# A change to a kernel

A Trainium2 kernel in raw Bass. Each change is traced through the code before it is run; then its result is given, and at the end why.

## The inputs

From the reference program:

~~~python
kernel_name = 'mk_gnn_preln_d4_gnn_r32_810f37'
~~~

The reference program's inputs, by name, type and shape:

~~~text
x: float32 [3125, 16]
src: int32 [103125]
dst: int32 [103125]
edge_attr_16: float32 [103125, 16]
L0_gnn_W1: float32 [16, 64]
L0_gnn_b1: float32 [64]
L0_gnn_W2: float32 [64, 64]
L0_gnn_b2: float32 [64]
L0_gnn_W3: float32 [64, 16]
L0_gnn_b3: float32 [16]
L1_gnn_pre_w1: float32 [16, 256]
L1_gnn_pre_b1: float32 [256]
L1_gnn_pre_w2: float32 [256, 256]
L1_gnn_pre_b2: float32 [256]
L1_gnn_conv_w: float32 [256, 256]
L1_gnn_conv_b: float32 [256]
L1_gnn_post_w1: float32 [512, 256]
L1_gnn_post_b1: float32 [256]
L1_gnn_post_w2: float32 [256, 16]
L1_gnn_post_b2: float32 [16]
L3_gnn_W_msg: float32 [16, 256]
L3_gnn_b_msg: float32 [256]
L3_gnn_W_attn: float32 [16, 256]
L3_gnn_b_attn: float32 [256]
~~~

## The kernel

This version passes the check below. Parts that the changes do not touch are left out, as marked.

~~~python
from contextlib import ExitStack
import concourse.bass as bass
from concourse import mybir
F32 = mybir.dt.float32
BF16 = mybir.dt.bfloat16
I32 = mybir.dt.int32
ALU = mybir.AluOpType
ACT = mybir.ActivationFunctionType
X = mybir.AxisListType.X
P = 128
NODES = 3125
EDGES = 103125
F = 16
TILES = -(-NODES // P)
NPAD = TILES * P
EPAD = -(-EDGES // P) * P
HID0 = 64
HID1 = 256
LN_EPS = 1e-5
W = 16
STRIPS = -(-(NODES + 1) // W)
COLS = STRIPS * W
GROUP = 2 * P
GROUPS = EPAD // GROUP
PAIRS = GROUPS + STRIPS - 1
RUNS = 2
HOTS = 5
BODY = 8 * HOTS
# ... lines 29 to 31 left out
PAIR_TILES = -(-TURNS * BODY // P)
QW = TILES * W
HALFQ = QW // 2
BANKS = 8
CHUNKS = 7
CW = COLS // CHUNKS
SLOTS = 4
GSTEPS = -(-(EPAD + (SLOTS - 1) * (NODES + 1)) // (SLOTS * P))
GTOTAL = GSTEPS * P
BG = 5
BLK = BG * SLOTS
BLOCKS = GSTEPS // BG
TURN = 4
TURNS_IN_CHUNK = 4
CH = F * F
ROW = 3 * CH
KE = 2 * F
# ... lines 49 to 57 stand in the diff
    def __init__(self, eng, sem):
        self.eng, self.sem, self.n = eng, sem, 0
    def add(self, ins):
        ins.then_inc(self.sem, 1)
        self.n += 1
    def then(self, ins):
        self.add(ins)
        self.wait_all()
    def wait_all(self):
        self.eng.wait_ge(self.sem, self.n)
def bc(ap, axis, n):
    shape = list(ap.shape)
    shape.insert(axis, n)
    return ap.unsqueeze(axis).broadcast_to(shape)
def program(nc, io, out):
    with ExitStack() as ctx:
        def sem(name):
            return ctx.enter_context(nc.semaphore(name))
        def dram(name, shape, dt):
            return nc.dram_tensor(name, shape, dt, kind="Internal").ap()
        keep = {
            "last_row": ctx.enter_context(nc.sbuf_tensor("last_row", [P, TILES], I32)),
            "x": ctx.enter_context(nc.sbuf_tensor("x_sb", [P, TILES, F], F32)),
            "ident": ctx.enter_context(nc.sbuf_tensor("ident", [P, P], F32)),
            "ones": ctx.enter_context(nc.sbuf_tensor("ones", [P, P], F32)),
# ... lines 83 to 97 left out
        with ExitStack() as graph:
            keep["edges"] = graph.enter_context(nc.sbuf_tensor("edges", [P, TILES, COLS + W], BF16))
            keep["deg"] = graph.enter_context(nc.sbuf_tensor("deg", [P, 3, TILES], F32))
            keep["indeg"] = graph.enter_context(nc.sbuf_tensor("indeg", [P, TILES], F32))
            keep["missing"] = graph.enter_context(nc.sbuf_tensor("missing", [P, GORDER, SLOTS], BF16))
            build_edges(nc, io, keep, d, sem)
            degrees(nc, io, keep, d, sem)
            with nc.sbuf_tensor("start", [P, GORDER], I32) as keep["start"]:
                with ExitStack() as fetching:
                    fetch = Fetch(nc, fetching, io, keep, d, sem)
# ... lines 108 to 114 stand in the diff
def build_edges(nc, io, keep, d, sem):
    ident, ones, edges = keep["ident"], keep["ones"], keep["edges"]
    with ExitStack() as ctx:
        def sb(name, shape, dt=F32):
            return ctx.enter_context(nc.sbuf_tensor(name, shape, dt))
# ... lines 120 to 128 left out
        with ExitStack() as prep:
            def tb(name, shape, dt=F32):
                return prep.enter_context(nc.sbuf_tensor(name, shape, dt))
# ... lines 132 to 153 left out
            tr = prep.enter_context(nc.psum_tensor("tr", [P, PAIR_TILES, 4, P], F32))
# ... lines 155 to 263 left out
        acc = ctx.enter_context(nc.psum_tensor("acc", [P, BANKS, 512], F32))
# ... lines 265 to 314 left out
def degrees(nc, io, keep, d, sem):
    ident, ones, edges, deg, indeg = (keep[n] for n in ("ident", "ones", "edges", "deg", "indeg"))
    with ExitStack() as ctx:
        def sb(name, shape, dt=F32):
            return ctx.enter_context(nc.sbuf_tensor(name, shape, dt))
# ... lines 320 to 323 left out
        turned = ctx.enter_context(nc.psum_tensor("turned", [P, TILES], F32))
        g_ready, g_sum, g_row, g_turn, g_raw, g_sqrt, g_dve, g_x = (
            sem(n) for n in ("g_ready", "g_sum", "g_row", "g_turn", "g_raw", "g_sqrt", "g_dve", "g_x"))
        with nc.Block() as block:
            @block.sync
            def _(sp):
                sp.dma_start(keep["x"][:, :, :], io["x"].rearrange("(t p) f -> p t f", p=P)).then_inc(g_x, 16)
                sp.wait_ge(g_x, 16)
            @block.tensor
            def _(pe):
                pe.wait_ge(g_ready, 1)
                times_edges(pe, nc, sums, [lambda k: ones_b[:, :]], edges, g_sum)
                pe.wait_ge(g_row, CHUNKS + 1)
                for t in range(TILES):
                    ins = nc.tensor.matmul(turned[:, t:t + 1], colsum[0:1, t * P:(t + 1) * P], ones[0:1, 0:1],
                                           start=True, stop=True)
                ins.then_inc(g_turn, 1)
            @block.vector
            def _(dve):
# ... lines 343 to 354 left out
                v.add(nc.vector.reciprocal(deg[:, 0, :], raw[:, 0, :]))
                v.then(nc.vector.reciprocal(deg[:, 2, :], raw[:, 1, :]))
            @block.scalar
            def _(act):
                act.wait_ge(g_raw, 1)
# ... lines 360 to 394 stand in the diff
        def sb(name, shape, dt=F32):
            return ctx.enter_context(nc.sbuf_tensor(name, shape, dt))
        upto, before = sb("upto", [P, P]), sb("before", [P, P])
        laneI, lane = sb("q_laneI", [P, 256], I32), sb("q_lane", [P, 256], BF16)
        numberI, number = sb("numberI", [P, GSTEPS], I32), sb("number", [P, GSTEPS])
# ... lines 400 to 403 left out
        total, cum, gend = sb("q_total", [P, TILES]), sb("q_cum", [P, TILES]), sb("gend", [P, TILES])
        hi, hiI, lo, off = (sb("q_hi", [P, TILES]), sb("q_hiI", [P, TILES], I32), sb("q_lo", [P, TILES]),
# ... lines 406 to 411 left out
        small = ctx.enter_context(nc.psum_tensor("q_small", [P, 2, TILES], F32))
# ... lines 413 to 513 left out
def layer_norm(dve, v, x, h, mean, cen, need_sqrt, sqrt_done, count):
# ... lines 515 to 518 left out
    v.then(dve.tensor_reduce(mean[:, :], h[:, :, :], X, ALU.add))
    dve.tensor_scalar(mean[:, :], mean[:, :], 1.0 / F, LN_EPS, ALU.mult, ALU.add).then_inc(need_sqrt, 1)
    dve.wait_ge(sqrt_done, count)
    v.then(dve.reciprocal(mean[:, :], mean[:, :]))
    v.then(dve.tensor_tensor(h[:, :, :], cen[:, :, :], bc(mean[:, :], 2, F), ALU.mult))
    v.then(dve.tensor_scalar(h[:, :, :], h[:, :, :], 0.0, None, ALU.max))
def split3(dve, v, value, rest, parts):
# ... lines 526 to 532 stand in the diff
        for g, lhs in enumerate(groups):
            for k in range(TILES):
                ins = nc.tensor.matmul(out[:, bass.ds(n, 1), 0:CW], lhs(k), edges[:, k, bass.ds(n * CW, CW)],
# ... lines 536 to 684 stand in the diff
    ident, edges, x = keep["ident"], keep["edges"], keep["x"]
    PART = 5
# ... lines 687 to 692 stand in the diff
        h, cen, mean = sb("h1", [P, TILES, F]), sb("cen1", [P, TILES, F]), sb("mean1", [P, TILES])
        w1, w2, wc = sb("pre_w1", [F, HID1]), sb("pre_w2", [P, 2, HID1]), sb("conv_w", [P, 2, HID1])
        b1, b2, bconv = sb("pre_b1", [P, 2]), sb("pre_b2", [P, 2]), sb("conv_b", [P, HID1])
        hT, a1T, h2T = sb("hT", [F, PN]), sb("a1T", [P, 2, PN]), sb("h2T_part", [P, 2, PN])
        m, rest = sb("m", [P, PART, HID1]), sb("m_rest", [P, PART, HID1])
# ... lines 698 to 705 stand in the diff
                sp.dma_start(w1[:, :], io["L1_gnn_pre_w1"]).then_inc(n_w, 16)
                sp.dma_start(w2[:, :, :], io["L1_gnn_pre_w2"].rearrange("(k p) n -> p k n", p=P)).then_inc(n_w, 16)
                sp.dma_start(wc[:, :, :], io["L1_gnn_conv_w"].rearrange("(k p) n -> p k n", p=P)).then_inc(n_w, 16)
                sp.dma_start(b1[:, :], io["L1_gnn_pre_b1"]).then_inc(n_w, 16)
                sp.dma_start(b2[:, :], io["L1_gnn_pre_b2"]).then_inc(n_w, 16)
                sp.dma_start(bconv[:, :], io["L1_gnn_conv_b"].rearrange("(a n) -> a n", a=1).broadcast_to([P, HID1])
                             ).then_inc(n_w, 16)
                for c in range(ROUNDS):
                    sp.wait_ge(n_h2T, 2 * (c + 1))
                    sp.dma_start(d["h2T"][:, :, c * PN:(c + 1) * PN].rearrange("k p n -> p k n"), h2T[:, :, :]
                                 ).then_inc(n_dh, 16)
                    sp.wait_ge(n_split, c + 1)
# ... lines 718 to 733 stand in the diff
                pe.wait_ge(n_h, 1)
                for c in range(ROUNDS):
                    if c:
                        pe.wait_ge(n_h2T, 2 * c)
                    for t in range(PART):
                        ins = nc.tensor.transpose(high[0:F, t // 4, (t % 4) * P:(t % 4 + 1) * P],
                                                  h[:, c * PART + t, :], ident[:, :])
# ... lines 741 to 790 left out
            def _(dve):
# ... lines 792 to 799 left out
                for c in range(ROUNDS):
# ... lines 801 to 807 left out
                    nc.vector.tensor_scalar(m[:, :, :], m[:, :, :], 0.0, None, ALU.max).then_inc(n_read, 1)
                    dve.wait_ge(n_read, c + 1)
                    if c:
                        dve.wait_ge(n_dm, 32 * c)
                    v.then(nc.vector.tensor_copy(parts[:, :, 0, :], m[:, :, :]))
                    v.then(nc.vector.tensor_tensor(rest[:, :, :], m[:, :, :], parts[:, :, 0, :], ALU.subtract))
# ... lines 814 to 820 stand in the diff
    with ExitStack() as ctx:
        def sb(name, shape, dt=F32):
            return ctx.enter_context(nc.sbuf_tensor(name, shape, dt))
        parts = sb("msg_parts", [P, 2, TILES, 3, P], BF16)
        stage = sb("agg_stage", [P, CW])
        got = [sb(f"got_order{v}", [P, TURN, SLOTS, KE]) for v in range(2)]
        efT = [sb(f"efT{v}", [SLOTS * KE, TURN, P]) for v in range(2)]
        rowsum, raw = keep["indeg"], deg[:, 1, :]
        acc = ctx.enter_context(nc.psum_tensor("acc1", [P, CHUNKS, 512], F32))
        tr = ctx.enter_context(nc.psum_tensor("tr1", [SLOTS * KE, TURN, P], F32))
        m_load = [sem("m_load0"), sem("m_load1")]
        m_store, m_sum, m_evac, m_dve, m_raw, m_sqrt = (sem("m_" + n) for n in "store sum evac dve raw sqrt".split())
# ... lines 833 to 838 stand in the diff
                do(n + f * CHUNKS)
        def gathered(eng, j, r):
            eng.wait_ge(u_load[r % 2], (j * 2 + (r // 2 + 1)) * 16)
# ... lines 842 to 849 stand in the diff
                load(0, 0)
                load(1, 1)
                def chunk(f, j):
                    for r in range(TURNS_IN_CHUNK):
                        turn = j * TURNS_IN_CHUNK + r
                        sp.wait_ge(y_evac, turn + 1)
                        if r < TURNS_IN_CHUNK - 2 or not isinstance(j, int) or j < 2 * CHUNKS - 1:
                            sp.wait_ge(y_copied, turn + 1)
                            load(turn + 2, r % 2)
                        groups = bass.ds(j * (TURNS_IN_CHUNK * TURN) + r * TURN, TURN)
                        sp.dma_start(d["ef_order"][:, groups, :], efT[r % 2][:, :, :]).then_inc(u_stored[r % 2], 16)
# ... lines 861 to 867 stand in the diff
                    chunk(1, n + CHUNKS)
                chunk(1, 2 * CHUNKS - 1)
# ... lines 870 to 875 stand in the diff
                    if f:
                        pe.wait_ge(m_evac, j - f * CHUNKS + 1)
# ... lines 878 to 890 stand in the diff
                                        tr[:, g, :], got[r % 2][:, g, :, :].rearrange("p c k -> p (c k)"), ident[:, :])
                                turned.then_inc(y_turned, 1)
                                r += 1
# ... lines 894 to 900 stand in the diff
                    later = not isinstance(j, int) or j > 0
                    for r in range(TURNS_IN_CHUNK):
                        act.wait_ge(y_turned, j * TURNS_IN_CHUNK + (r + 1))
                        if r >= 2 or later:
                            act.wait_ge(u_stored[r % 2], (j * 2 + r // 2) * 16)
                        nc.scalar.copy(efT[r % 2][:, :, :], tr[:, :, :]).then_inc(y_evac, 1)
# ... lines 907 to 917 left out
            def _(dve):
                def chunk(j):
                    for r in range(TURNS_IN_CHUNK):
# ... lines 921 to 928 left out
                        turn = j * TURNS_IN_CHUNK + r
# ... lines 930 to 944 left out
    ident, x = keep["ident"], keep["x"]
    with ExitStack() as ctx:
        def sb(name, shape, dt=F32):
            return ctx.enter_context(nc.sbuf_tensor(name, shape, dt))
        w1, w2 = sb("post_w1", [P, 4, HID1]), sb("post_w2", [P, 2, F])
        b1, b2 = sb("post_b1", [P, 2]), sb("post_b2", [F, 1])
# ... lines 951 to 1015 left out
            def _(dve):
                nc.vector.memset(oT[:, COLS:NPAD], 0.0).then_inc(p_tail, 1)
                dve.wait_ge(p_x, 1)
                v = Line(dve, p_dve)
                v.then(nc.vector.tensor_tensor(x[:, :, :], x[:, :, :],
                                               xps[:, :].rearrange("p (t f) -> p t f", f=F), ALU.add))
def layer2(nc, io, keep, d, sem):
    ident, ones, edges, deg, x = (keep[n] for n in ("ident", "ones", "edges", "deg", "x"))
    with ExitStack() as ctx:
        def sb(name, shape, dt=F32):
            return ctx.enter_context(nc.sbuf_tensor(name, shape, dt))
        parts = sb("parts2", [P, TILES, P], BF16)
        h, cen, mean = sb("h_2", [P, TILES, F]), sb("cen2", [P, TILES, F]), sb("mean2", [P, TILES])
        agg = sb("agg2", [3 * F, NPAD])
        sel = sb("sel2", [3 * F, F])
        blank = sb("blank", [1, 2 * CH])
        acc = ctx.enter_context(nc.psum_tensor("acc2", [P, CHUNKS, 512], F32))
        small = ctx.enter_context(nc.psum_tensor("small2", [P, TILES * F], F32))
        r_sel, r_dve, r_sq, r_sqd, r_parts, r_agg, r_evac, r_small, r_h, r_st, r_blank = (
            sem("r_" + s) for s in "sel dve sq sqd parts agg evac small h st blank".split())
        with nc.Block() as block:
# ... lines 1037 to 1047 left out
            def _(pool):
                nc.gpsimd.memset(blank[:, :], 0.0).then_inc(r_blank, 1)
                pool.wait_ge(r_blank, 1)
                nc.gpsimd.memset(blank[:, 0:2 * CH].rearrange("p (i a o) -> p i a o", a=2, o=F)[:, :, 0, :], 1.0
                                 ).then_inc(r_blank, 1)
# ... lines 1053 to 1063 left out
            def _(act):
                for n in range(2):
                    act.wait_ge(r_sq, n + 1)
                    nc.scalar.activation(mean[:, :], mean[:, :], ACT.Sqrt).then_inc(r_sqd, 1)
                    if n == 0:
                        for c in range(CHUNKS):
                            act.wait_ge(r_agg, c + 1)
                            nc.scalar.copy(agg[:, c * CW:(c + 1) * CW], acc[0:3 * F, c, 0:CW]).then_inc(r_evac, 1)
            @block.vector
            def _(dve):
                v = Line(dve, r_dve)
                v.add(nc.vector.memset(parts[:, :, :], 0.0))
# ... lines 1076 to 1082 stand in the diff
                                               bc(deg[:, 2, :], 2, F), ALU.mult))
                v.then(nc.vector.tensor_tensor(x[:, :, :], x[:, :, :], h[:, :, :], ALU.add))
                layer_norm(dve, v, x, h, mean, cen, r_sq, r_sqd, 2)
                nc.vector.tensor_copy(cen[:, :, :], h[:, :, :]).then_inc(r_h, 1)
class Steps:
    def __init__(self, eng, sem):
        self.eng, self.sem, self.n = eng, sem, 0
    def add(self, ins):
        ins.then_inc(self.sem, 1)
        self.n += 1
        return self.n
    def wait(self, n):
        self.eng.wait_ge(self.sem, n)
    def then(self, ins):
        self.wait(self.add(ins))
# ... lines 1098 to 1101 left out
def attention(nc, io, keep, d, sem, out):
    ident, ones, x = keep["ident"], keep["ones"], keep["x"]
    with ExitStack() as ctx:
        def sb(name, shape, dt=F32, c=ctx):
            return c.enter_context(nc.sbuf_tensor(name, shape, dt))
# ... lines 1107 to 1116 left out
        def sb(name, shape, dt=F32):
            return ctx.enter_context(nc.sbuf_tensor(name, shape, dt))
# ... lines 1119 to 1123 left out
        before, this, after = (ids[:, n, :] for n in range(3))
        with nc.Block() as block:
            @block.sync
            def _(sp):
                for n in range(3):
                    sp.dma_start(ids[:, n, :], d["node_wide"][n:n + GTOTAL].rearrange("(p j) -> p j", p=P)
                                 ).then_inc(k_load, 16)
                sp.wait_ge(k_load, 48)
            @block.gpsimd
            def _(pool):
                nc.gpsimd.iota(headI[:, :], [[1, 1]], base=-1, channel_multiplier=GSTEPS).then_inc(k_head, 1)
# ... lines 1135 to 1160 left out
    src, ident = keep["src"], keep["ident"]
# ... lines 1162 to 1173 left out
        def sb(name, shape, dt=F32):
            return ctx.enter_context(nc.sbuf_tensor(name, shape, dt))
# ... lines 1176 to 1185 left out
        pairs = sb("pairs", [P, BG, 2 * F, F])
# ... lines 1187 to 1247 left out
                def gather(u, b, copies):
                    pool.wait_ge(a_gix[u], copies)
                    pool.sem_inc(a_go, 1)
                    for s in range(BLK):
                        nc.gpsimd.indirect_dma_start(
                            out=hs[u][:, s, :], out_offset=None, in_=d["h_table"],
                            in_offset=bass.IndirectOffsetOnAxis(ap=gix[u][:, s:s + 1], axis=0)).then_inc(a_gather[u], 16)
# ... lines 1255 to 1289 left out
                    def add(g):
                        if before is not None:
                            summed(u, before, g)
# ... lines 1293 to 1526 left out
    ident, ones = keep["ident"], keep["ones"]
    with ExitStack() as ctx:
        def sb(name, shape, dt=F32):
            return ctx.enter_context(nc.sbuf_tensor(name, shape, dt))
# ... lines 1531 to 1534 left out
        cols = sb("cols", [P, 12, P])
        sh = sb("sh", [P, 2, P])
        tmp = sb("mtmp", [P, 2, 4, P])
        acc = sb("macc", [P, 2, 2, P])
# ... lines 1539 to 1574 left out
            def _(act):
                for n in range(2):
                    act.wait_ge(j_in, n + 1)
                    nc.scalar.activation(tmp[:, :, 2 * n:2 * n + 2, :], tmp[:, :, 2 * n:2 * n + 2, :], ACT.Exp
                                         ).then_inc(j_exp, 1)
# ... lines 1580 to 1634 left out
    ROUNDS = TILES // PART
    full = NODES // P
    with ExitStack() as ctx:
        def sb(name, shape, dt=F32):
            return ctx.enter_context(nc.sbuf_tensor(name, shape, dt))
# ... lines 1640 to 1652 left out
            def _(sp):
                sp.wait_ge(z_dve, ROUNDS)
                sp.dma_start(out[0:full * P, :].rearrange("(t p) f -> p t f", p=P), x[:, 0:full, :]).then_inc(z_out, 16)
                sp.dma_start(out[full * P:NODES, :], x[0:NODES - full * P, full, :]).then_inc(z_out, 16)
                sp.wait_ge(z_out, 32)
# ... lines 1658 to 1718 left out
    io = {k[3:]: nc.dram_tensor(k, v.shape, mb.dt.from_np(v.dtype), kind="ExternalInput").ap()
          for k, v in arrays.items()}
# ... lines 1721 to 1723 left out
~~~

## The check

Each version is built for the chip and then run in the instruction-level simulator with its race detector on. The run must end, and the outputs must be finite and agree with the reference within bounds. A version can fail by a data race, a semaphore race, a deadlock, NaN or inf, wrong values, a read of memory that it has not written, or a refusal by the build. The simulator fills memory that was never written with NaN and refuses most reads of bytes that still belong to an earlier tile.

## Change 1, to the kernel above

~~~diff
--- before.py
+++ after.py
@@ -49,9 +49,15 @@
 SPARE = NPAD - 1
 GORDER = 2 * CHUNKS * TURNS_IN_CHUNK * TURN
 BIG = 1e30
-FETCH0 = GORDER // TURN // 2 - 5
+TURNS_ALL = GORDER // TURN
+FETCH0, FETCH1 = 23, 38
+FRONT = (CHUNKS + 1) // 2
+BACK = CHUNKS - FRONT
+FRONT_TILES = FRONT * CW // P
 FAR = 1 << 20
 assert EPAD % GROUP == 0 and COLS % CHUNKS == 0 and GSTEPS % BG == 0 and BLOCKS % 2 == 0
+assert FRONT_TILES * P == FRONT * CW and BACK * CW < (TILES - FRONT_TILES) * P <= FRONT * CW
+assert (TURNS_ALL - FETCH1) * TURN % (W // 2) == 0 and (TURNS_ALL - FETCH1) * TURN <= TILES * W // 2
 assert GORDER >= GSTEPS and GSTEPS <= 256 and (2 * CHUNKS) * (COLS // (2 * CHUNKS)) == COLS
 assert PAIR_TILES * P >= TURNS * BODY and QW <= 512 and 2 * HALFQ <= 512
 class Line:
@@ -108,7 +114,7 @@
                     edge_groups(nc, io, keep, d, sem)
                     layer0(nc, io, keep, d, sem, fetch)
                     layer1_nodes(nc, io, keep, d, sem, fetch)
-            layer1_sum(nc, io, keep, d, sem)
+            layer1_sum(nc, io, keep, d, sem, fetch)
             layer1_post(nc, io, keep, d, sem)
             layer2(nc, io, keep, d, sem)
         attention(nc, io, keep, d, sem, out)
@@ -360,35 +366,38 @@
                 nc.scalar.activation(raw[:, :, :], raw[:, :, :], ACT.Sqrt).then_inc(g_sqrt, 1)
                 act.wait_ge(g_sqrt, 1)
 class Fetch:
-    PAIRS = GORDER // TURN // 2
+    ROOMS = 3
     def __init__(self, nc, ctx, io, keep, d, sem):
         self.nc, self.edge_rows, self.start, self.edges_order = nc, io["edge_rows"], keep["start"], d["edges_order"]
-        self.ix = [ctx.enter_context(nc.sbuf_tensor(f"ix{v}", [P, TURN], I32)) for v in range(2)]
-        self.got = [ctx.enter_context(nc.sbuf_tensor(f"got{v}", [P, TURN, SLOTS * KE], F32)) for v in range(2)]
-        self.gathered = [sem("y_gather0"), sem("y_gather1")]
-        self.stored = [sem("y_stored0"), sem("y_stored1")]
-        self.y_idx, self.y_go = sem("y_idx"), sem("y_go")
-    def gather(self, pool, i, v):
-        nc = self.nc
-        nc.gpsimd.tensor_copy(self.ix[v][:, :], self.start[:, bass.ds(i * (2 * TURN) + v * TURN, TURN)]
-                              ).then_inc(self.y_idx, 1)
-        pool.wait_ge(self.y_idx, i * 2 + (v + 1))
-        pool.sem_inc(self.y_go, 1)
+        self.got = [ctx.enter_context(nc.sbuf_tensor(f"got{v}", [P, TURN, SLOTS * KE], F32)) for v in range(self.ROOMS)]
+        self.gathered = [sem(f"y_gather{v}") for v in range(self.ROOMS)]
+        self.stored = [sem(f"y_stored{v}") for v in range(self.ROOMS)]
+        self.kept = sem("y_kept")
+    def index(self, g):
+        return self.start[:, g:g + 1]
+    def gather(self, pool, turn, index, got):
+        v = turn % self.ROOMS
+        self.wait_room(pool, v, turn)
         for g in range(TURN):
-            nc.gpsimd.indirect_dma_start(
-                out=self.got[v][:, g, :], out_offset=None, in_=self.edge_rows,
-                in_offset=bass.IndirectOffsetOnAxis(ap=self.ix[v][:, g:g + 1], axis=0)).then_inc(self.gathered[v], 16)
-    def gather_again(self, pool, i, v):
-        pool.wait_ge(self.gathered[v], i * (16 * TURN))
-        pool.wait_ge(self.stored[v], i * 16)
-        self.gather(pool, i, v)
-    def store(self, sp, i, v):
-        sp.wait_ge(self.gathered[v], i * (16 * TURN) + 16 * TURN)
-        sp.dma_start(self.edges_order[bass.ds(i * (2 * P) + v * P, P), :],
-                     self.got[v][:, :, :].rearrange("p g n -> p (g n)")).then_inc(self.stored[v], 16)
-    def wait_stored(self, sp, pairs):
-        for v in range(2):
-            sp.wait_ge(self.stored[v], 16 * pairs)
+            self.nc.gpsimd.indirect_dma_start(
+                out=got[v][:, g, :], out_offset=None, in_=self.edge_rows,
+                in_offset=bass.IndirectOffsetOnAxis(ap=index(turn * TURN + g), axis=0)).then_inc(self.gathered[v], 16)
+    def store(self, eng, turn, got):
+        v = turn % self.ROOMS
+        eng.wait_ge(self.gathered[v], 16 * TURN * (turn // self.ROOMS + 1))
+        if turn > FETCH1:
+            eng.wait_ge(self.kept, 16 * (turn - FETCH1))
+        eng.dma_start(self.edges_order[turn * P:(turn + 1) * P, :], got[v][:, :, :].rearrange("p g n -> p (g n)")
+                      ).then_inc(self.kept if turn >= FETCH1 else self.stored[v], 16)
+    def wait_room(self, eng, v, turns):
+        early, late = range(v, min(turns, FETCH1), self.ROOMS), range(v, turns, self.ROOMS)
+        if early:
+            eng.wait_ge(self.stored[v], 16 * len(early))
+        if late and late[-1] >= FETCH1:
+            eng.wait_ge(self.kept, 16 * (late[-1] + 1 - FETCH1))
+    def wait_stored(self, eng, turns):
+        for v in range(self.ROOMS):
+            self.wait_room(eng, v, turns)
 def edge_groups(nc, io, keep, d, sem):
     ones, indeg, start, missing = keep["ones"], keep["indeg"], keep["start"], keep["missing"]
     with ExitStack() as ctx:
@@ -526,7 +535,7 @@
     v.then(dve.tensor_copy(parts[0], value))
     v.then(dve.tensor_tensor(rest, value, parts[0], ALU.subtract))
     v.then(dve.tensor_copy(parts[1], rest))
-    v.then(dve.tensor_tensor(parts[2], rest, parts[1], ALU.subtract))
+    return dve.tensor_tensor(parts[2], rest, parts[1], ALU.subtract)
 def times_edges(pe, nc, out, groups, edges, done):
     last = len(groups) - 1
     with pe.Fori(0, CHUNKS) as n:
@@ -536,149 +545,208 @@
                                        start=(g == 0 and k == 0), stop=(g == last and k == TILES - 1))
         ins.then_inc(done, 1)
 def layer0(nc, io, keep, d, sem, fetch):
-    ident, ones, edges, deg, x = (keep[n] for n in ("ident", "ones", "edges", "deg", "x"))
+    ident, edges, deg, x = (keep[n] for n in ("ident", "edges", "deg", "x"))
     dis = deg[:, 0, :]
     with ExitStack() as ctx:
         def sb(name, shape, dt=F32):
             return ctx.enter_context(nc.sbuf_tensor(name, shape, dt))
-        parts = sb("parts", [P, TILES, 2 * P], BF16)
+        parts = sb("parts", [P, TILES, 3 * HID0], BF16)
         y = sb("y", [P, TILES, HID0])
         rest = sb("rest", [P, TILES, HID0])
-        mean = sb("mean", [P, TILES])
+        mean, dis2, root = sb("mean", [P, TILES]), sb("dis2", [P, TILES]), sb("root", [P, TILES])
         agg = sb("agg", [P, NPAD])
-        w1, w2, w3 = sb("w1", [3 * F, HID0]), sb("w2", [2 * HID0, HID0]), sb("w3", [HID0, F])
-        sel = sb("sel", [3 * F, F])
-        b1, b2, b3 = sb("b1", [P, HID0]), sb("b2", [P, HID0]), sb("b3", [P, F])
+        w1, w2, w3 = sb("w1", [HID0 + 3 * F, HID0]), sb("w2", [2 * HID0, HID0]), sb("w3", [HID0, F])
+        sel = sb("sel", [HID0 + 3 * F, F])
+        b1, b2, b3 = sb("b1", [P, HID0]), sb("b2", [TILES, HID0]), sb("b3", [P, F])
+        rootT = sb("rootT", [TILES, P])
         h = rest[:, :, 0:F]
         cen = rest[:, :, F:2 * F]
-        h2T = sb("h2T_sb", [HID0, 4 * P])
+        bias2 = y[0:TILES, :, :]
         acc = ctx.enter_context(nc.psum_tensor("acc0", [P, CHUNKS, 512], F32))
         small = ctx.enter_context(nc.psum_tensor("small0", [P, 512], F32))
-        (c_w, c_dve, c_sq, c_sqd, c_parts, c_agg, c_evac, c_small, c_used) = (
-            sem(n) for n in ("c_w", "c_dve", "c_sq", "c_sqd", "c_parts", "c_agg", "c_evac", "c_small", "c_used"))
-        G1 = [range(t, min(t + 8, TILES)) for t in range(0, TILES, 8)]
-        G3 = [range(t, min(t + 4, TILES)) for t in range(0, TILES, 4)]
+        (c_w, c_dve, c_sq, c_sqd, c_turned, c_rootT, c_parts, c_agg, c_evac, c_small, c_used, c_z, c_relu) = (
+            sem("c_" + n) for n in "w dve sq sqd turned rootT parts agg evac small used z relu".split())
+        GROUP_TILES = [range(t, min(t + 7, TILES)) for t in range(0, TILES, 7)]
+        NG = len(GROUP_TILES)
+        LOADS = 18
+        PASS1, PASS2 = FRONT, FRONT + CHUNKS
+        def cw(n):
+            return slice(n * CW, (n + 1) * CW)
+        def node_cols(t):
+            low, at = (0, t) if t < FRONT_TILES else (HID0, t - FRONT_TILES)
+            return slice(low, low + 3 * F), slice(at * P, (at + 1) * P)
         with nc.Block() as block:
             @block.sync
             def _(sp):
-                for a in range(3):
-                    sp.dma_start(w1[a * F:(a + 1) * F, :], io["L0_gnn_W1"]).then_inc(c_w, 16)
-                    sp.dma_start(sel[a * F:(a + 1) * F, :], ident[0:F, 0:F]).then_inc(c_w, 16)
+                for low in (0, HID0):
+                    for a in range(3):
+                        at = slice(low + a * F, low + (a + 1) * F)
+                        sp.dma_start(w1[at, :], io["L0_gnn_W1"]).then_inc(c_w, 16)
+                        sp.dma_start(sel[at, :], ident[0:F, 0:F]).then_inc(c_w, 16)
                 for a in range(2):
                     sp.dma_start(w2[a * HID0:(a + 1) * HID0, :], io["L0_gnn_W2"]).then_inc(c_w, 16)
                 sp.dma_start(w3[:, :], io["L0_gnn_W3"]).then_inc(c_w, 16)
                 for b, name in ((b1, "L0_gnn_b1"), (b2, "L0_gnn_b2"), (b3, "L0_gnn_b3")):
                     sp.dma_start(b[:, :], io[name].rearrange("(a n) -> a n", a=1).broadcast_to(list(b.shape))
                                  ).then_inc(c_w, 16)
-                with sp.Fori(0, FETCH0) as i:
-                    for v in range(2):
-                        fetch.store(sp, i, v)
-                sp.wait_ge(c_w, 16 * 12)
-                fetch.wait_stored(sp, FETCH0)
+                for turn in range(FETCH0):
+                    fetch.store(sp, turn, fetch.got)
+                sp.wait_ge(c_w, 16 * LOADS)
             @block.gpsimd
             def _(pool):
-                for v in range(2):
-                    fetch.gather(pool, 0, v)
-                with pool.Fori(1, FETCH0) as i:
-                    for v in range(2):
-                        fetch.gather_again(pool, i, v)
+                for turn in range(FETCH0):
+                    fetch.gather(pool, turn, fetch.index, fetch.got)
             @block.scalar
             def _(act):
+                def evacuate(count, rows, n):
+                    act.wait_ge(c_agg, count)
+                    nc.scalar.activation(agg[0:rows, cw(n)], acc[0:rows, n, 0:CW], ACT.Copy).then_inc(c_evac, 1)
                 act.wait_ge(c_sq, 1)
                 nc.scalar.activation(mean[:, :], mean[:, :], ACT.Sqrt).then_inc(c_sqd, 1)
-                for rnd, rows in ((0, 3 * F), (1, P), (2, 3 * F)):
-                    for n in range(CHUNKS):
-                        act.wait_ge(c_agg, rnd * CHUNKS + n + 1)
-                        nc.scalar.activation(agg[0:rows, n * CW:(n + 1) * CW], acc[0:rows, n, 0:CW],
-                                             ACT.Copy).then_inc(c_evac, 1)
-                act.wait_ge(c_evac, 3 * CHUNKS)
+                for n in range(FRONT):
+                    evacuate(n + 1, P if n < BACK else HID0, n)
+                for n in range(CHUNKS + 1):
+                    if n < CHUNKS:
+                        evacuate(PASS1 + n + 1, P, n)
+                    if n:
+                        act.wait_ge(c_z, n)
+                        nc.scalar.activation(agg[0:HID0, cw(n - 1)], acc[0:HID0, n - 1, 0:CW], ACT.Relu
+                                             ).then_inc(c_relu, 1)
+                for n in range(FRONT):
+                    evacuate(PASS2 + n + 1, P if n < BACK else HID0, n)
+                act.wait_ge(c_evac, PASS2 + FRONT)
             @block.tensor
             def _(pe):
-                lo = lambda k: parts[:, k, 0:P]
-                hi = lambda k: parts[:, k, P:2 * P]
+                def beside(k):
+                    for n in range(FRONT):
+                        ins = nc.tensor.matmul(acc[0:HID0, n, 0:CW], parts[:, k, 0:HID0], edges[:, k, cw(n)],
+                                               start=(k == 0), stop=(k == TILES - 1))
+                        if n < BACK:
+                            ins = nc.tensor.matmul(acc[HID0:P, n, 0:CW], parts[:, k, 0:HID0], edges[:, k, cw(FRONT + n)],
+                                                   start=(k == 0), stop=(k == TILES - 1))
+                        if k == TILES - 1:
+                            ins.then_inc(c_agg, 1)
+                def second(k):
+                    for n in range(0, CHUNKS, 2):
+                        both = range(n, min(n + 2, CHUNKS))
+                        def two_parts():
+                            for a in both:
+                                ins = nc.tensor.matmul(acc[:, a, 0:CW], parts[:, k, 0:2 * HID0], edges[:, k, cw(a)],
+                                                       start=(k == 0), stop=(k == TILES - 1))
+                                if k == TILES - 1:
+                                    ins.then_inc(c_agg, 1)
+                        if k == 0:
+                            two_parts()
+                        for a in both:
+                            low = (a - n) * HID0
+                            nc.tensor.matmul(acc[low:low + HID0, a, 0:CW], parts[:, k, 2 * HID0:3 * HID0],
+                                             edges[:, k, cw(a)], start=False, stop=False)
+                        if k:
+                            two_parts()
+                def first_layer(g):
+                    for i, t in enumerate(GROUP_TILES[g]):
+                        rows, cols = node_cols(t)
+                        ins = nc.tensor.matmul(small[:, i * HID0:(i + 1) * HID0], agg[rows, cols], w1[rows, :],
+                                               start=True, stop=True)
+                    ins.then_inc(c_small, 1)
+                def second_layer(n):
+                    nc.tensor.matmul(acc[0:HID0, n, 0:CW], w2[:, :], agg[:, cw(n)], start=True, stop=False)
+                    for t in range(n * CW // P, ((n + 1) * CW - 1) // P + 1):
+                        a, e = max(n * CW, t * P), min((n + 1) * CW, (t + 1) * P)
+                        ins = nc.tensor.matmul(acc[0:HID0, n, a - n * CW:e - n * CW], bias2[:, t, :],
+                                               rootT[:, a - t * P:e - t * P], start=False, stop=((n + 1) * CW <= (t + 1) * P))
+                    ins.then_inc(c_z, 1)
+                def third_layer(g):
+                    pe.wait_ge(c_used, NG + g)
+                    for t in GROUP_TILES[g]:
+                        ins = nc.tensor.matmul(small[:, t * F:(t + 1) * F], agg[0:HID0, t * P:(t + 1) * P], w3[:, :],
+                                               start=True, stop=True)
+                    ins.then_inc(c_small, 1)
+                pe.wait_ge(c_dve, 1)
+                nc.tensor.transpose(small[0:TILES, 0:P], root[:, :], ident[:, :]).then_inc(c_turned, 1)
                 pe.wait_ge(c_parts, 1)
-                times_edges(pe, nc, acc, [lo], edges, c_agg)
-                pe.wait_ge(c_w, 16 * 12)
-                pe.wait_ge(c_evac, CHUNKS)
-                for g, tiles in enumerate(G1):
-                    if g:
-                        pe.wait_ge(c_used, g)
-                    for t in tiles:
-                        ins = nc.tensor.matmul(small[:, (t % 8) * HID0:(t % 8 + 1) * HID0],
-                                               agg[0:3 * F, t * P:(t + 1) * P], w1[:, :], start=True, stop=True)
-                    ins.then_inc(c_small, 1)
-                pe.wait_ge(c_parts, 2)
-                times_edges(pe, nc, acc, [lo, hi], edges, c_agg)
-                pe.wait_ge(c_evac, 2 * CHUNKS)
-                n1 = len(G1)
-                for g, tiles in enumerate(G1):
-                    pe.wait_ge(c_used, n1 + g)
-                    for t in tiles:
-                        ins = nc.tensor.matmul(small[:, (t % 8) * HID0:(t % 8 + 1) * HID0],
-                                               agg[:, t * P:(t + 1) * P], w2[:, :], start=True, stop=True)
-                    ins.then_inc(c_small, 1)
-                for g, tiles in enumerate(G3):
-                    pe.wait_ge(c_used, 2 * n1 + 2 * g)
-                    for t in tiles:
-                        ins = nc.tensor.transpose(small[0:HID0, (t % 4) * P:(t % 4 + 1) * P], y[:, t, :], ident[:, :])
-                    ins.then_inc(c_small, 1)
-                    pe.wait_ge(c_used, 2 * n1 + 2 * g + 1)
-                    for t in tiles:
-                        ins = nc.tensor.matmul(small[:, (t % 4) * F:(t % 4 + 1) * F],
-                                               h2T[:, (t % 4) * P:(t % 4 + 1) * P], w3[:, :], start=True, stop=True)
-                    ins.then_inc(c_small, 1)
-                pe.wait_ge(c_parts, 3)
-                times_edges(pe, nc, acc, [lo], edges, c_agg)
-                pe.wait_ge(c_evac, 3 * CHUNKS)
-                for t in range(TILES):
-                    ins = nc.tensor.matmul(small[:, t * F:(t + 1) * F], agg[0:3 * F, t * P:(t + 1) * P], sel[:, :],
-                                           start=True, stop=True)
+                for k in range(TILES):
+                    beside(k)
+                pe.wait_ge(c_w, 16 * LOADS)
+                pe.wait_ge(c_rootT, 1)
+                pe.wait_ge(c_evac, 2)
+                first_layer(0)
+                pe.wait_ge(c_used, 1)
+                pe.wait_ge(c_evac, FRONT)
+                first_layer(1)
+                for g, tiles in enumerate(GROUP_TILES):
+                    pe.wait_ge(c_parts, 2 + g)
+                    for k in tiles:
+                        second(k)
+                    if g + 2 < NG:
+                        pe.wait_ge(c_used, g + 2)
+                        first_layer(g + 2)
+                pe.wait_ge(c_parts, 2 + NG)
+                for n in range(CHUNKS):
+                    pe.wait_ge(c_evac, PASS1 + n + 1)
+                    second_layer(n)
+                    if n and n % 2 == 0:
+                        pe.wait_ge(c_relu, n)
+                        third_layer(n // 2 - 1)
+                pe.wait_ge(c_relu, CHUNKS)
+                third_layer(NG - 1)
+                for g, tiles in enumerate(GROUP_TILES):
+                    pe.wait_ge(c_parts, 3 + NG + g)
+                    for k in tiles:
+                        beside(k)
+                pe.wait_ge(c_evac, PASS2 + 2)
+                for i in range(FRONT_TILES):
+                    if i == FRONT_TILES // 2:
+                        pe.wait_ge(c_evac, PASS2 + FRONT)
+                    for t, total in ((i, small), (FRONT_TILES + i, acc[:, CHUNKS - 1, :])):
+                        if t < TILES:
+                            rows, cols = node_cols(t)
+                            ins = nc.tensor.matmul(total[:, i * F:(i + 1) * F], agg[rows, cols], sel[rows, :],
+                                                   start=True, stop=True)
                 ins.then_inc(c_small, 1)
             @block.vector
             def _(dve):
                 v = Line(dve, c_dve)
-                v.add(nc.vector.memset(parts[:, :, :], 0.0))
+                v.add(nc.vector.reciprocal(root[:, :], dis))
+                v.add(nc.vector.tensor_tensor(dis2[:, :], dis, dis, ALU.mult))
+                v.add(nc.vector.memset(parts[:, :, 3 * F:HID0], 0.0))
                 v.add(nc.vector.memset(agg[:, COLS:NPAD], 0.0))
+                v.add(nc.vector.memset(agg[:, BACK * CW:(TILES - FRONT_TILES) * P], 0.0))
                 layer_norm(dve, v, x, h, mean, cen, c_sq, c_sqd, 1)
                 v.then(nc.vector.tensor_tensor(y[:, :, 0:F], h, bc(dis, 2, F), ALU.mult))
-                split3(dve, v, y[:, :, 0:F], cen, [parts[:, :, a * F:(a + 1) * F] for a in range(3)])
-                nc.vector.tensor_copy(mean[:, :], dis).then_inc(c_parts, 1)
-                dve.wait_ge(c_w, 16 * 12)
-                small_count = 0
-                for rnd, b in ((0, b1), (1, b2)):
-                    for g, tiles in enumerate(G1):
-                        a, e = tiles[0], tiles[-1] + 1
-                        small_count += 1
-                        dve.wait_ge(c_small, small_count)
-                        part = y[:, a:e, :]
-                        v.then(nc.vector.tensor_tensor(
-                            part, small[:, 0:(e - a) * HID0].rearrange("p (t f) -> p t f", f=HID0),
-                            bc(dis[:, a:e], 2, HID0), ALU.mult))
-                        v.then(nc.vector.tensor_tensor(part, part, bc(b[:, :], 1, e - a), ALU.add))
-                        nc.vector.tensor_scalar(part, part, 0.0, None, ALU.max).then_inc(c_used, 1)
-                    if rnd == 0:
-                        dve.wait_ge(c_used, len(G1))
-                        v.then(nc.vector.tensor_tensor(y[:, :, :], y[:, :, :], bc(dis, 2, HID0), ALU.mult))
-                        split3(dve, v, y[:, :, :], rest[:, :, :],
-                               [parts[:, :, a * HID0:(a + 1) * HID0] for a in range(3)])
-                        nc.vector.tensor_copy(mean[:, :], dis).then_inc(c_parts, 1)
-                for g, tiles in enumerate(G3):
+                split3(dve, v, y[:, :, 0:F], cen, [parts[:, :, a * F:(a + 1) * F] for a in range(3)]
+                       ).then_inc(c_parts, 1)
+                dve.wait_ge(c_turned, 1)
+                nc.vector.tensor_copy(rootT[:, :], small[0:TILES, 0:P]).then_inc(c_rootT, 1)
+                dve.wait_ge(c_w, 16 * LOADS)
+                for g, tiles in enumerate(GROUP_TILES):
                     a, e = tiles[0], tiles[-1] + 1
-                    small_count += 1
-                    dve.wait_ge(c_small, small_count)
-                    nc.vector.tensor_copy(h2T[:, 0:(e - a) * P], small[0:HID0, 0:(e - a) * P]).then_inc(c_used, 1)
-                    small_count += 1
-                    dve.wait_ge(c_small, small_count)
-                    nc.vector.tensor_tensor(h[:, a:e, :], small[:, 0:(e - a) * F].rearrange("p (t f) -> p t f", f=F),
-                                            bc(dis[:, a:e], 2, F), ALU.mult).then_inc(c_used, 1)
-                dve.wait_ge(c_used, 2 * len(G1) + 2 * len(G3))
-                v.add(nc.vector.memset(parts[:, :, 3 * F:2 * P], 0.0))
-                split3(dve, v, h, cen, [parts[:, :, a * F:(a + 1) * F] for a in range(3)])
-                nc.vector.tensor_copy(mean[:, :], dis).then_inc(c_parts, 1)
-                small_count += 1
-                dve.wait_ge(c_small, small_count)
-                v.then(nc.vector.tensor_tensor(h, small[:, 0:TILES * F].rearrange("p (t f) -> p t f", f=F),
-                                               bc(dis, 2, F), ALU.mult))
+                    part, some = y[:, a:e, :], bc(dis[:, a:e], 2, HID0)
+                    dve.wait_ge(c_small, g + 1)
+                    nc.vector.tensor_tensor(part, small[:, 0:(e - a) * HID0].rearrange("p (t f) -> p t f", f=HID0), some,
+                                            ALU.mult).then_inc(c_used, 1)
+                    dve.wait_ge(c_used, g + 1)
+                    v.then(nc.vector.tensor_tensor(part, part, bc(b1[:, :], 1, e - a), ALU.add))
+                    v.then(nc.vector.scalar_tensor_tensor(part, part, 0.0, some, ALU.max, ALU.mult))
+                    split3(dve, v, part, rest[:, a:e, :],
+                           [parts[:, a:e, k * HID0:(k + 1) * HID0] for k in range(3)]).then_inc(c_parts, 1)
+                dve.wait_ge(c_parts, 1 + NG)
+                nc.vector.tensor_tensor(bias2, bc(ident[0:TILES, 0:TILES], 2, HID0), bc(b2[:, :], 1, TILES), ALU.mult
+                                        ).then_inc(c_parts, 1)
+                for g, tiles in enumerate(GROUP_TILES):
+                    a, e = tiles[0], tiles[-1] + 1
+                    dve.wait_ge(c_small, NG + g + 1)
+                    v.add(nc.vector.memset(parts[:, a:e, 3 * F:HID0], 0.0))
+                    nc.vector.tensor_tensor(h[:, a:e, :], small[:, a * F:e * F].rearrange("p (t f) -> p t f", f=F),
+                                            bc(dis2[:, a:e], 2, F), ALU.mult).then_inc(c_used, 1)
+                    dve.wait_ge(c_used, NG + g + 1)
+                    split3(dve, v, h[:, a:e, :], cen[:, a:e, :],
+                           [parts[:, a:e, k * F:(k + 1) * F] for k in range(3)]).then_inc(c_parts, 1)
+                dve.wait_ge(c_small, 2 * NG + 1)
+                for a, e, total in ((0, FRONT_TILES, small), (FRONT_TILES, TILES, acc[:, CHUNKS - 1, :])):
+                    v.then(nc.vector.tensor_tensor(h[:, a:e, :],
+                                                   total[:, 0:(e - a) * F].rearrange("p (t f) -> p t f", f=F),
+                                                   bc(dis[:, a:e], 2, F), ALU.mult))
                 v.then(nc.vector.tensor_tensor(h, h, bc(b3[:, :], 1, TILES), ALU.add))
                 v.then(nc.vector.tensor_tensor(x[:, :, :], x[:, :, :], h, ALU.add))
 def layer1_nodes(nc, io, keep, d, sem, fetch):
@@ -687,6 +755,7 @@
     PN = PART * P
     HALF = PN // 2
     ROUNDS = TILES // PART
+    PER = (FETCH1 - FETCH0) // ROUNDS
     with ExitStack() as ctx:
         def sb(name, shape, dt=F32):
             return ctx.enter_context(nc.sbuf_tensor(name, shape, dt))
@@ -698,8 +767,8 @@
         parts = sb("m_parts", [P, PART, 3, HID1], BF16)
         low = ctx.enter_context(nc.psum_tensor("low1", [P, 4, 512], F32))
         high = ctx.enter_context(nc.psum_tensor("high1", [P, 4, 512], F32))
-        (n_w, n_dve, n_sq, n_sqd, n_h, n_tr, n_hT, n_a, n_a1, n_h2, n_h2T, n_m, n_read, n_split, n_dh, n_dm) = (
-            sem("n_" + s) for s in "w dve sq sqd h tr hT a a1 h2 h2T m read split dh dm".split())
+        (n_w, n_dve, n_sq, n_sqd, n_h, n_tr, n_hT, n_a, n_a1, n_h2, n_h2T, n_m, n_read, n_split, n_dh, n_dm, n_left) = (
+            sem("n_" + s) for s in "w dve sq sqd h tr hT a a1 h2 h2T m read split dh dm left".split())
         with nc.Block() as block:
             @block.sync
             def _(sp):
@@ -718,16 +787,19 @@
                     for f in range(2):
                         sp.dma_start(d["msg"][f, :, c * PART:(c + 1) * PART, :, :],
                                      parts[:, :, :, f * P:(f + 1) * P]).then_inc(n_dm, 16)
-                    for v in range(2):
-                        fetch.store(sp, FETCH0 + c, v)
+                    for turn in range(FETCH0 + c * PER, FETCH0 + (c + 1) * PER):
+                        fetch.store(sp, turn, fetch.got)
                 sp.wait_ge(n_dh, 16 * ROUNDS)
                 sp.wait_ge(n_dm, 32 * ROUNDS)
-                fetch.wait_stored(sp, fetch.PAIRS)
+                fetch.wait_stored(sp, FETCH1)
             @block.gpsimd
             def _(pool):
-                for c in range(ROUNDS):
-                    for v in range(2):
-                        fetch.gather_again(pool, FETCH0 + c, v)
+                left = edges[:, 0:(TURNS_ALL - FETCH1) * TURN // (W // 2), COLS:COLS + W].bitcast(I32)
+                nc.gpsimd.tensor_copy(left, fetch.start[:, FETCH1 * TURN:GORDER].rearrange("p (t i) -> p t i", i=W // 2)
+                                      ).then_inc(n_left, 1)
+                for turn in range(FETCH0, FETCH1):
+                    fetch.gather(pool, turn, fetch.index, fetch.got)
+                pool.wait_ge(n_left, 1)
             @block.tensor
             def _(pe):
                 pe.wait_ge(n_w, 16 * 6)
@@ -814,7 +886,8 @@
                     v.then(nc.vector.tensor_copy(parts[:, :, 1, :], rest[:, :, :]))
                     nc.vector.tensor_tensor(parts[:, :, 2, :], rest[:, :, :], parts[:, :, 1, :], ALU.subtract
                                             ).then_inc(n_split, 1)
-def layer1_sum(nc, io, keep, d, sem):
+def layer1_sum(nc, io, keep, d, sem, fetch):
+    SECOND = CHUNKS - 1
     edges, deg, ident = keep["edges"], keep["deg"], keep["ident"]
     src_order, missing = keep["src"], keep["missing"]
     SCOLS = COLS // (2 * CHUNKS * TURNS_IN_CHUNK)
@@ -833,6 +906,13 @@
         u_load = [sem("u_load0"), sem("u_load1")]
         u_stored = [sem("u_stored0"), sem("u_stored1")]
         y_turned, y_evac, y_copied, y_masked = (sem("u_" + n) for n in "turned evac copied masked".split())
+        lent = parts[:, 1, :, :, :].rearrange("p t a n -> p (t a n)")
+        words = 2 * TURN * SLOTS * KE
+        room = [lent[:, v * words:(v + 1) * words].bitcast(F32).rearrange("p (g n) -> p g n", g=TURN)
+                for v in range(fetch.ROOMS)]
+        def left(g):
+            at, k = divmod(g - FETCH1 * TURN, W // 2)
+            return edges[:, at, COLS + 2 * k:COLS + 2 * k + 2].bitcast(I32)
         def chunks(eng, f, do):
             do(f * CHUNKS)
             with eng.Fori(1, CHUNKS) as n:
@@ -842,8 +922,7 @@
         with nc.Block() as block:
             @block.sync
             def _(sp):
-                for f in range(2):
-                    sp.dma_start(parts[:, f, :, :, :], d["msg"][f]).then_inc(m_load[f], 16)
+                sp.dma_start(parts[:, 0, :, :, :], d["msg"][0]).then_inc(m_load[0], 16)
                 def load(turn, v):
                     sp.dma_start(got[v][:, :, :, :].rearrange("p g c k -> p (g c k)"),
                                  d["edges_order"][bass.ds(turn * P, P), :]).then_inc(u_load[v], 16)
@@ -861,7 +940,11 @@
                     sp.wait_ge(m_evac, j + 1)
                     sp.dma_start(d["aggT"][f, :, bass.ds((j - f * CHUNKS) * CW, CW)], stage[:, :]).then_inc(m_store, 16)
                 chunk(0, 0)
-                with sp.Fori(1, CHUNKS) as n:
+                with sp.Fori(1, SECOND) as n:
+                    chunk(0, n)
+                fetch.wait_stored(sp, TURNS_ALL)
+                sp.dma_start(parts[:, 1, :, :, :], d["msg"][1]).then_inc(m_load[1], 16)
+                with sp.Fori(SECOND, CHUNKS) as n:
                     chunk(0, n)
                 chunk(1, CHUNKS)
                 with sp.Fori(1, CHUNKS - 1) as n:
@@ -870,6 +953,13 @@
                 sp.wait_ge(m_store, 16 * 2 * CHUNKS)
                 for s in u_stored:
                     sp.wait_ge(s, 16 * CHUNKS * TURNS_IN_CHUNK)
+            @block.gpsimd
+            def _(pool):
+                for turn in range(FETCH1, TURNS_ALL):
+                    fetch.gather(pool, turn, left, room)
+                    if turn > FETCH1:
+                        fetch.store(pool, turn - 1, room)
+                fetch.store(pool, TURNS_ALL - 1, room)
             @block.tensor
             def _(pe):
                 def chunk(f, j):
@@ -878,13 +968,14 @@
                     n, r = 0, 0
                     for a in range(3):
                         for k in range(TILES):
-                            ins = nc.tensor.matmul(acc[:, bass.ds(j - f * CHUNKS, 1), 0:CW], parts[:, f, k, a, :],
-                                                   edges[:, k, bass.ds((j - f * CHUNKS) * CW, CW)],
+                            at = j - f * CHUNKS
+                            ins = nc.tensor.matmul(acc[:, at, 0:CW], parts[:, f, k, a, :],
+                                                   edges[:, k, at * CW:(at + 1) * CW],
                                                    start=(n == 0), stop=(n == 3 * TILES - 1))
                             n += 1
                             if n == (r + 1) * 3 * TILES // TURNS_IN_CHUNK - 4:
                                 pe.wait_ge(y_masked, j * TURNS_IN_CHUNK + (r + 1))
-                                if r or not isinstance(j, int) or j > 0:
+                                if r or j > 0:
                                     pe.wait_ge(y_evac, j * TURNS_IN_CHUNK + r)
                                 for g in range(TURN):
                                     turned = nc.tensor.transpose(
@@ -894,7 +985,8 @@
                     ins.then_inc(m_sum, 1)
                 for f in range(2):
                     pe.wait_ge(m_load[f], 16)
-                    chunks(pe, f, lambda j: chunk(f, j))
+                    for j in range(f * CHUNKS, (f + 1) * CHUNKS):
+                        chunk(f, j)
             @block.scalar
             def _(act):
                 def chunk(j):
@@ -1076,7 +1168,7 @@
                 v.add(nc.vector.memset(agg[:, COLS:NPAD], 0.0))
                 layer_norm(dve, v, x, h, mean, cen, r_sq, r_sqd, 1)
                 v.then(nc.vector.tensor_tensor(h[:, :, :], h[:, :, :], bc(deg[:, 1, :], 2, F), ALU.mult))
-                split3(dve, v, h[:, :, :], cen[:, :, :], [parts[:, :, a * F:(a + 1) * F] for a in range(3)])
+                v.then(split3(dve, v, h[:, :, :], cen[:, :, :], [parts[:, :, a * F:(a + 1) * F] for a in range(3)]))
                 nc.vector.tensor_copy(mean[:, :], deg[:, 1, :]).then_inc(r_parts, 1)
                 dve.wait_ge(r_small, 1)
                 v.then(nc.vector.tensor_tensor(h[:, :, :], small[:, :].rearrange("p (t f) -> p t f", f=F),
~~~

### Trace

1. Hunks in diff order.
- Constants: FETCH0=23 and FETCH1=38 now count turns; TURNS_ALL, FRONT, BACK, FRONT_TILES and two asserts are new.
- Call site: `layer1_sum` takes `fetch`.
- `Fetch`: three rooms instead of two, no `ix`, sems `y_gather*`, `y_stored*`, `y_kept`.
- `split3` returns its last instruction without waiting.
- `layer0` is rewritten: `parts`, `agg`, `y`, `root`, `rootT`, `dis2`, `bias2`, PSUM `acc0` (7 banks), `small0` (1 bank), thirteen `c_*` sems.
- `layer1_nodes`: three turns per round; indices copied to the spare columns of `edges`; `n_left`.
- `layer1_sum`: rooms lent from `parts[:, 1]`, a pool stream, a later load of `msg[1]`, an unrolled PE loop.
- `layer2`: `v.then(split3(...))`.

2. Constants. COLS=3136, CW=448, TILES=25, GORDER=224, so TURNS_ALL=56, FRONT=4, BACK=3, FRONT_TILES=14. 14*128=1792=4*448. 1344 < 1408 <= 1792. (56-38)*4=72, a multiple of 8 and at most 200. The asserts hold.

3. Space. `layer1_nodes` gains 2016 bytes (room +2048, `ix` -32).
- Graph part: edges 157600, deg 300, indeg 100, missing 1792, start 896, rooms 6144: 166832.
- Own: h/cen/mean 3300, weights 5120, biases 1040, hT 2560, a1T and h2T 10240, m and rest 10240, parts 7680: 40180.
- Visible keeps: 100+1600+512+512=2724. Sum 209736, plus unseen keeps U.
- The passing `layer1_sum` holds 159792+38400+1792+4096+4096=208176, plus 2724 gives 210900, plus U. The Trainium skill's SBUF page leaves about 208 KiB, so U is at most about 1,900.
- Then `layer1_nodes` needs at most about 211,600. It fits. `layer0` shrinks: parts -3200 and h2T -2048 outweigh rootT +512, two vectors +200 and the room.

4. Fetch, front turns. Turn 0, 1, 2 have empty ranges and gather at once from `start`, written in an earlier block. Turn 3: `stored[0]` >= 16, from the store of turn 0. Store 3 waits `gathered[0]` >= 64*2=128. Turn 22: v=1, seven earlier turns, `stored[1]` >= 112. Is a removed `wait_ge(gathered)` missed? The store waited for the full gather count before it was issued, and the gather waits for that store's full 16. Closed.

5. `layer0` no longer ends with `wait_stored`. Stores of turns 20 to 22 may cross the block. Turn 23 in the next block has v=2, range(2,23,3) has seven members, wait 112, which is the store of turn 20. `got` lives in `fetching`, so it is not freed. At the end of `layer1_nodes`, `wait_stored(sp, FETCH1)` asks for 13, 13 and 12 stores: 38. PER=3 and five rounds cover 23 to 37.

6. `layer0` first pass. PE waits `c_dve` 1, which is the reciprocal, first on a strict FIFO engine. It transposes `root` to `small[0:25, 0:128]`. `rootT` is copied before `first_layer(0)` through `c_rootT`. Could a padded node's `root` be inf and poison the transpose? `dis` comes from a reciprocal and the old code multiplied it into matmul operands for all 25 tiles, so an infinite `dis` would already have given NaN; an exact zero would need an infinite root of degree. The degree lines are partly left out; nothing printed gives zero.
`beside` reads `parts[:, k, 0:64]`: 48 columns from split3, 16 from the memset. The two starts in one bank are on partitions 0-63 and 64-127; the PSUM page clears bits only in the quadrants written, so neither start destroys the other.

7. Evacuation and `first_layer`. Count 2 gives columns 0:896, tiles 0-6. Count 4 gives the rest. Tile 24 reads rows 64:112, columns 1280:1408; 1344:1408 is the memset, ordered before ACT by layer_norm's `v.then` and `c_sq`. `w1` rows 64:112 are loaded; DMA count 12+2+1+3=18=LOADS. Rows 48:64 are not read.

8. Second pass. PE waits `c_parts` 2+g; DVE gives 1 at the start and 2, 3, 4, 5 for the groups. After g=0 PE waits `c_used` 2, which needs only `c_small` 2, already issued. After g=1 it waits 3. No cycle. DVE overwrites `parts` only after `c_small` 1, behind all of `beside`. At k=0 the full 128-row start precedes the third part; at k=24 the third part comes first and the increment is on the full one. Chunk pairs put it at rows 0 or 64, and `w2` is stacked twice, so both sum right. `c_agg` reaches 4+7=11=PASS2.

9. `second_layer`. `bias2[k,t,f]` = ident*b2, so the added term is b2*root of each node. n=0 takes t=0..3; n=6 takes t=21..24 and ends at 3136. Relu(Wa + b*root), times dis, equals the layer, since dis is positive; `dis2` supplies the next factor too. `bias2` overwrites `y` after `c_parts` 5, when no op reads `y`. ACT evacuates n, then relus n-1 after `c_z` n; PE needs `c_evac` 4+n+1 for n. At n=2, `c_relu` 2 needs `c_z` 2: available. `third_layer(0)` uses columns to 896, (1) to 1792, (2) to 2688, (3) to 3200 with the zeroed tail. `c_used` 4, 5, 6, 7 are all reachable.

10. Third pass. `c_parts` 7 to 10 follow bias2's 6. `parts` columns 48:64 are zeroed again after all `second` reads. Is a stale value read? `agg[64:128, 1344:1408]` keeps second-pass data, which tile 24 reads for nodes 3136 to 3199. They are finite and beyond NODES=3125. Those rows held b3-based values before, so their zero weight in `edges` was already relied on.
Final matmuls with low rows go to `small`, high rows to bank 6. The PSUM page forbids different row tiles in one bank at once; these are different banks. In `first_layer` row halves change only between groups 1 and 2, with a `c_used` wait between. `small` was read by DVE before `c_parts` 10. `c_small` reaches 9=2*NG+1.

11. Spare columns. `left` is [P, 9, 8] int32 from `start[:, 152:224]`, 72 values; byte offset 6272 is 4-aligned. Edge indices near 103168 are below 2^24, so an fp32 copy is exact. Matmuls stop at column 3136. `pool.wait_ge(n_left, 1)` closes the block. In the reader, g=223 gives at=8, k=7: the last word.

12. `layer1_sum` rooms. `parts[:, 1]` has 9600 bf16, three rooms use 3072. Turn 38 goes to v=2 and waits 192 on `stored[2]`. Turn 41 waits `kept` 16, whose store (38) was issued at turn 39: no deadlock. Store 39 waits gathered[0] >= 64*14 and kept >= 16. Each kept store waits for all earlier ones, so no partial counts mix.
The sp queue loads at most turn 25 through chunk 5, then `wait_stored(sp, 56)` asks for kept 288=16*18, then `msg[1]` overwrites the rooms. Turn 38 is loaded after that. PE reads `parts[:, 1]` only after `m_load[1]`. The pool does not wait on sp, so no cycle.

13. PE unrolled: `at` is 0..6; `m_evac` wait is j-7+1 for f=1, as before. `layer2` keeps the wait on split3. Other callers in left-out lines, if any, cannot be judged.

14. No fault was found. The riskiest new access is the gather into `parts[:, 1]` against the load of `msg[1]`, closed by `fetch.wait_stored(sp, TURNS_ALL)`; next is the split bank in `beside`, closed by the quadrant rule. The residual risk is in left-out lines and builder rules on partition offset 64. The forecast is a pass.

Verdict before the run: it passes the check (chance of passing: 80 in 100).

### Result

The version passed the check. It also gave the right result on a Trainium2 chip.

## Why change 1 passed

A near version failed with a data race:

~~~text
PsumBankConflict: PSUM bank conflict (core 0): PE WRITE(small0) and the earlier DVE READ(small0) both use PSUM bank 7, partitions 0-31, and nothing orders them: the earlier instruction is DVE instruction #1582 and engine PE is only synchronized with DVE instructions through #1580.
Prior Instruction I-3885 : DVE TensorTensor out=[dt.float32@rest_set:[[1600, 128], [64, 7], [1, 16]]] in=[dt.float32@small0_set:[[512, 128], [1, 112]], dt.float32@dis2_set:[[25, 128], [1, 7], [0, 16]]] op=AluOpType.mult  update:S[c_dve]++1
[cut]
~~~

From that version to this one (the hunks that bear on the fault; 5 others are left out):

~~~diff
--- before.py
+++ after.py
@@ -650,9 +658,10 @@
                     ins.then_inc(c_z, 1)
                 def third_layer(g):
+                    pe.wait_ge(c_used, NG + g)
                     for t in GROUP_TILES[g]:
                         ins = nc.tensor.matmul(small[:, t * F:(t + 1) * F], agg[0:HID0, t * P:(t + 1) * P], w3[:, :],
                                                start=True, stop=True)
                     ins.then_inc(c_small, 1)
-                pe.wait_ge(c_root, 1)
+                pe.wait_ge(c_dve, 1)
                 nc.tensor.transpose(small[0:TILES, 0:P], root[:, :], ident[:, :]).then_inc(c_turned, 1)
                 pe.wait_ge(c_parts, 1)
@@ -721,17 +733,19 @@
                 dve.wait_ge(c_parts, 1 + NG)
                 nc.vector.tensor_tensor(bias2, bc(ident[0:TILES, 0:TILES], 2, HID0), bc(b2[:, :], 1, TILES), ALU.mult
-                                        ).then_inc(c_bias, 1)
+                                        ).then_inc(c_parts, 1)
                 for g, tiles in enumerate(GROUP_TILES):
                     a, e = tiles[0], tiles[-1] + 1
                     dve.wait_ge(c_small, NG + g + 1)
                     v.add(nc.vector.memset(parts[:, a:e, 3 * F:HID0], 0.0))
-                    v.then(nc.vector.tensor_tensor(h[:, a:e, :],
-                                                   small[:, a * F:e * F].rearrange("p (t f) -> p t f", f=F),
-                                                   bc(dis2[:, a:e], 2, F), ALU.mult))
+                    nc.vector.tensor_tensor(h[:, a:e, :], small[:, a * F:e * F].rearrange("p (t f) -> p t f", f=F),
+                                            bc(dis2[:, a:e], 2, F), ALU.mult).then_inc(c_used, 1)
+                    dve.wait_ge(c_used, NG + g + 1)
                     split3(dve, v, h[:, a:e, :], cen[:, a:e, :],
                            [parts[:, a:e, k * F:(k + 1) * F] for k in range(3)]).then_inc(c_parts, 1)
                 dve.wait_ge(c_small, 2 * NG + 1)
-                v.then(nc.vector.tensor_tensor(h, small[:, 0:TILES * F].rearrange("p (t f) -> p t f", f=F),
-                                               bc(dis, 2, F), ALU.mult))
+                for a, e, total in ((0, FRONT_TILES, small), (FRONT_TILES, TILES, acc[:, CHUNKS - 1, :])):
+                    v.then(nc.vector.tensor_tensor(h[:, a:e, :],
+                                                   total[:, 0:(e - a) * F].rearrange("p (t f) -> p t f", f=F),
+                                                   bc(dis[:, a:e], 2, F), ALU.mult))
                 v.then(nc.vector.tensor_tensor(h, h, bc(b3[:, :], 1, TILES), ALU.add))
                 v.then(nc.vector.tensor_tensor(x[:, :, :], x[:, :, :], h, ALU.add))
~~~

In the third-layer phase, PE and DVE share the single bank of `small0`. `third_layer(g)` writes small group after group while DVE reads the previous group's columns in the same bank. The columns are disjoint, but the PSUM skill page sets the hazard by bank and quadrant, not by address.

Two lines keep it right. DVE's read ends in `.then_inc(c_used, 1)`, and `third_layer` opens with `pe.wait_ge(c_used, NG + g)`. With NG=4, group 0 waits for 4, the four first-layer reads. Groups 1, 2 and 3 wait for 5, 6 and 7, one more read each.

The near version had no wait in `third_layer`, and the read went through `v.then(...)` on `c_dve`. The message shows that read: a multiply of seven tiles by `dis2`, `update:S[c_dve]++1`, DVE #1582, while PE was synchronized only through #1580. PE's instruction id is cut. The writer is likely the next group's `third_layer`: in the version that passed, the final sums stand behind a `c_parts` wait for every group, and the near version's lines there are not printed.

This version also sends the high-row final sums to `acc[:, CHUNKS - 1, :]`, so the two row tiles use different banks. `c_relu` at CHUNKS had already closed ACT's last access there. No printed run shows the mixed-row form failing.

The trace in hindsight. The forecast was right. Step 9 covers the deciding place but closes only half of it: "`c_used` 4, 5, 6, 7 are all reachable" excludes a deadlock, yet the trace never says that 5 to 7 order PE's writes behind DVE's reads of the same bank. Step 10 handles the row tiles and the later sums. Step 6 on `dis` rests on left-out degree lines, and step 10 on padded rows having carried no weight before. The pass settles both for these inputs. Step 3's bound on unseen tensors also held: the build took the kernel. Step 12's room counts, 192, 16 and 288, recount correctly.

To carry over. When PE fills one PSUM bank group by group while DVE reads earlier groups, check that each new write waits for the previous read, even at disjoint columns. A count that can be reached still has to be shown to cover that read.
